# A change to a kernel

A Trainium2 kernel in raw Bass. Each change is traced through the code before it is run; then its result is given, and at the end why.

## The inputs

From the reference program:

~~~python
kernel_name = 'mk_gnn_preln_d1_gnn_r32_a22cc9'
_drawn_inputs = setup_inputs
def setup_inputs(seed: int=0):
    np.random.seed(seed)
    _w = jnp.asarray
    def _rec_inputs():
        import jax
        import jax.numpy as jnp
        _gk = jax.random.key(seed)
        x = -0.000202 + 1 * jax.random.normal(jax.random.fold_in(_gk, 1), (50000, 128), jnp.float32)
        src = jax.random.randint(jax.random.fold_in(_gk, 2), (25000,), 0, 50000, jnp.int32)
        dst = jnp.minimum((50000 * jax.random.uniform(jax.random.fold_in(_gk, 3), (25000,)) ** 2.0).astype(jnp.int32), 49999)
        _o = jnp.argsort(dst, stable=True)
        src = src[_o]
        dst = dst[_o]
        edge_weight = jax.random.uniform(jax.random.fold_in(_gk, 12), (25000,), jnp.float32, 0.0, 0.999998)
        return (x, src, dst, edge_weight)
    x, src, dst, edge_weight = _rec_inputs()
    def _L0_gnn_setup():
        import jax, jax.numpy as jnp
        import numpy as np
        N, E, H = (50000, 25000, 128)
        LN_EPS = 1e-05
        def layer_norm(x, gamma, beta):
            mu = jnp.mean(x, axis=-1, keepdims=True)
            var = jnp.mean((x - mu) ** 2, axis=-1, keepdims=True)
            return (x - mu) * jax.lax.rsqrt(var + LN_EPS) * gamma + beta
        key = jax.random.key(seed)
        ks = jax.random.split(key, 8)
        sc = 1.0 / np.sqrt(2 * H)
        return {'x': jax.random.normal(ks[0], (N, H), dtype=jnp.float32), 'edge_index': jax.random.randint(ks[1], (2, E), 0, N, dtype=jnp.int64), 'edge_weights': jax.random.uniform(ks[2], (E,), dtype=jnp.float32), 'msg_w': jax.random.normal(ks[3], (2 * H, H), dtype=jnp.float32) * sc, 'msg_b': jnp.zeros((H,), jnp.float32), 'msg_g': jnp.ones((H,), jnp.float32), 'msg_beta': jnp.zeros((H,), jnp.float32), 'upd_w': jax.random.normal(ks[4], (2 * H, H), dtype=jnp.float32) * sc, 'upd_b': jnp.zeros((H,), jnp.float32), 'upd_g': jnp.ones((H,), jnp.float32), 'upd_beta': jnp.zeros((H,), jnp.float32), 'gate_w': jax.random.normal(ks[5], (H, 1), dtype=jnp.float32) / np.sqrt(H), 'gate_b': jnp.zeros((1,), jnp.float32)}
    _L0_gnn_all = _L0_gnn_setup()
    _L0_gnn_in = {k: v for k, v in _L0_gnn_all.items() if k in ('msg_w', 'msg_b', 'msg_g', 'msg_beta', 'upd_w', 'upd_b', 'upd_g', 'upd_beta', 'gate_w', 'gate_b')}
    del _L0_gnn_all
    return {'x': x, 'src': src, 'dst': dst, 'edge_weight': edge_weight, 'L0_gnn_msg_w': _L0_gnn_in['msg_w'], 'L0_gnn_msg_b': _L0_gnn_in['msg_b'], 'L0_gnn_msg_g': _L0_gnn_in['msg_g'], 'L0_gnn_msg_beta': _L0_gnn_in['msg_beta'], 'L0_gnn_upd_w': _L0_gnn_in['upd_w'], 'L0_gnn_upd_b': _L0_gnn_in['upd_b'], 'L0_gnn_upd_g': _L0_gnn_in['upd_g'], 'L0_gnn_upd_beta': _L0_gnn_in['upd_beta'], 'L0_gnn_gate_w': _L0_gnn_in['gate_w'], 'L0_gnn_gate_b': _L0_gnn_in['gate_b']}
def setup_inputs(seed=0):
    import zlib
    import numpy as np
    out = dict(_drawn_inputs(seed))
    spreads = {'L0_gnn_msg_b': (0.0, 0.659),
     'L0_gnn_msg_g': (1.0, 0.6),
     'L0_gnn_msg_beta': (0.0, 0.8),
     'L0_gnn_upd_b': (0.0, 0.1),
     'L0_gnn_upd_g': (1.0, 0.2),
     'L0_gnn_upd_beta': (0.0, 0.276)}
    factors = {}
    for name, (base, spread) in spreads.items():
        noise = np.random.default_rng([zlib.crc32(name.encode()), seed]).standard_normal(out[name].shape)
        drawn = base * np.exp(spread * noise) if base else spread * noise
        out[name] = jnp.asarray(drawn.astype(out[name].dtype))
    for name, factor in factors.items():
        out[name] = (out[name] * factor).astype(out[name].dtype)
    return out
~~~

## The kernel

This version passes the check below. Parts that the changes do not touch are left out, as marked.

~~~python
from contextlib import ExitStack
import concourse.bass as bass
from concourse import mybir
N, E, H = 50000, 25000, 128
P = 128
G = 4
NG = -(-N // (P * G))
LAST_BASE = N - P * G
LAST_IN_PM = max(g for g in range(NG) if g % 4 == 2)
J = 196
EG = J // G
EPAD = P * J
FULL = E // J
REST = E - FULL * J
WIDE = 112
RING = 32
EARLY = 5
AHEAD = 8
REFILLED = 36
EPS = 1e-5
ROOT = float(H) ** 0.5
BIAS = 3 * H + 1
FAR = float(1 << 20)
TINY = 1e-30
NO_NODE = 1 << 17
EUN = 8
XS = 8
BORDERS1, VIOLATIONS, FLAG, BORDERS2, MATRICES, WEIGHTS, INDICES = 3, 7, 8, 10, 14, 26, 36
f32, bf16, i32 = mybir.dt.float32, mybir.dt.bfloat16, mybir.dt.int32
u32, u8 = mybir.dt.uint32, mybir.dt.uint8
ALU, ACT, AX = mybir.AluOpType, mybir.ActivationFunctionType, mybir.AxisListType
class Group:
    def __init__(self, at, turn=None, un=0, bases=None):
        self.at, self.turn, self.un, self.bases = at, turn, un, bases
    def back(self, k):
        return Group(self.at - k, self.turn, self.un, self.bases)
    def times(self, c, d=0):
        return c * self.at + d if self.turn is None else self.turn * (c * self.un) + (c * self.at + d)
    def rounds(self, c, d=0, ring=4):
        a = c * (self.at // ring) + d
        return a if self.turn is None else self.turn * (c * self.un // ring) + a
class Steps:
    def __init__(self, sem, per):
        self.sem, self.per, self.eng, self.g, self.n = sem, per, None, None, 0
    def begin(self, eng, g):
        self.eng, self.g, self.n = eng, g, 0
    def mark(self, ins):
        self.n += 1
        assert self.n <= self.per
        ins.then_inc(self.sem, 1)
    def wait(self):
        self.eng.wait_ge(self.sem, self.g.times(self.per, self.n))
    def after(self, eng, g, n=None):
        eng.wait_ge(self.sem, g.times(self.per, self.per if n is None else n))
def run_steps(eng, step, n_groups, skew, lead, un, first=0, beside=None):
    turns = (n_groups - 1 - lead) // un
    stop = lead + turns * un
    for s in range(first, lead):
        step(Group(s))
    with eng.Fori(0, turns) as i:
        bases = {}
        for u in range(un):
            step(Group(lead + u, i, un, bases))
    for s in range(stop, n_groups + skew):
        step(Group(s))
        if beside is not None and s >= n_groups:
            beside(Group(s - n_groups))
def live(g, n_groups):
    return g.turn is not None or 0 <= g.at < n_groups
def beyond(g, n):
    return g.turn is not None or g.at >= n
def build(nc, x, src, dst, edge_weight, msg_w, msg_b, msg_g, msg_beta, upd_w, upd_b, upd_g, upd_beta,
          gate_w, gate_b, out):
    ctx = ExitStack()
    nc.disable_value_cache = True
    with ctx:
        def sb(name, shape, dt=f32):
            return ctx.enter_context(nc.sbuf_tensor(name, shape, dt))
        def sem(name):
            return ctx.enter_context(nc.semaphore(name))
        def sem4(name):
            return [sem(f"{name}{i}") for i in range(4)]
        sums_dram = nc.dram_tensor("running_sums", (EPAD, H), f32).ap()
        sorted_dram = nc.dram_tensor("sorted_edges", (EPAD, 4), i32).ap()
# ... lines 85 to 88 left out
        ht_src = work[:, 8 * G * H:10 * G * H].rearrange("p (a f) -> p a f", a=2)
        t_buf = work[:, 10 * G * H:14 * G * H].rearrange("p (a k h) -> p a k h", a=4, h=H)
        dev_t = work[0:G + 1, 12 * G * H + 2 * H:13 * G * H].rearrange("p (a h) -> p a h", a=2)
        shifts = work[0:G + 1, 13 * G * H:14 * G * H]
        hrow = sb("hrow", [P, 4, G, H])
        acc = sb("acc", [P, 4, G, H])
        at_ = sb("at", [P, 2, G * H])
        xload = sb("xload", [P, XS, G, H])
        junk = sb("junk", [P, 2, G, H], bf16)
        w_all = sb("w_all", [P, 4, H])
# ... lines 99 to 123 left out
        rs = sb("rs", [P, 4, 16])
# ... lines 125 to 137 left out
        grs = sb("grs", [P, 4, G])
# ... lines 139 to 150 left out
        def pre(i, n=J):
            return prep[:, i * (J + 4):i * (J + 4) + n]
# ... lines 153 to 160 left out
        TAIL_SLOT = EG - RING
# ... lines 162 to 170 left out
        pt = ctx.enter_context(nc.psum_tensor("pt", [P, 2, G * H], f32))
        pm = ctx.enter_context(nc.psum_tensor("pm", [P, G, H], f32))
        pa = ctx.enter_context(nc.psum_tensor("pa", [P, G * H], f32))
        py = ctx.enter_context(nc.psum_tensor("py", [P, 2, G, 2 * H], f32))
# ... lines 175 to 195 left out
        s_x = [sem(f"x_loaded{i}") for i in range(XS)]
# ... lines 197 to 202 left out
        def stages(kind, names):
            return {n: Steps(sem(f"{kind}_{n}"), per) for n, per in names.items()}
# ... lines 205 to 219 left out
        nd = stages("node", {"stats": 2, "nb": 1, "gain": 3, "mix": 1, "ln": 1, "rstd": 1, "h": 1, "ht": 1, "post": 1,
                             "flip": 1, "upd": 1, "final": 1,
                             "grs": 1,
                             "devt": 1,
                             "dev": 1,
                             "shift": 1,
# ... lines 226 to 239 left out
        def rows4(v):
            return v.rearrange("p (k h) -> p k h", h=H)
        def slot(g, part, base=None, n=G):
            if g.turn is None:
                a = (g.at % RING) * 2 * G * H + part * G * H
                return rows4(ring[:, a:a + n * H])
            return rows4(ring[:, bass.ds(base + (g.at % EUN * 2 + part) * G * H, n * H)])
        def slot_base(eng, g):
            if g.turn is None:
                return None
            b = g.at // EUN
            if b not in g.bases:
                g.bases[b] = eng.snap(((g.turn + b) % (RING // EUN)) * (EUN * 2 * G * H))
            return g.bases[b]
        def one_mark(L, eng, g, ins):
            L.begin(eng, g)
            L.mark(ins)
        def row_stats(L, g, rows, at):
            for m in range(rows.shape[1]):
                last = nc.vector.bn_stats(st[:, g.at % 4, at + m, :], rows[:, m, :])
            return last
        def aggregate(L, g, n):
            for m in range(n):
                last = nc.vector.bn_aggr(mv[:, (g.at + 1) % 4, m, :], st[:, g.at % 4, m, :])
            L.mark(last)
        def moment(L, g, n, which):
            s4 = (g.at + 1) % 4
            v = st[:, g.at % 4, 0:n, :]
            if which == 0:
                nc.vector.tensor_tensor(mv[:, s4, 0:n, 0], v[:, :, 1], v[:, :, 4], ALU.add)
                nc.vector.tensor_tensor(s_dif[:, 0:n], v[:, :, 1], v[:, :, 4], ALU.subtract)
                L.mark(nc.vector.tensor_tensor(s_var[:, 0:n], v[:, :, 2], v[:, :, 5], ALU.add))
            elif which == 1:
                L.mark(nc.vector.tensor_tensor(s_dif[:, 0:n], s_dif[:, 0:n], s_dif[:, 0:n], ALU.mult))
            else:
                L.mark(nc.vector.scalar_tensor_tensor(mv[:, s4, 0:n, 1], s_dif[:, 0:n], H / 4, s_var[:, 0:n],
                                                      ALU.mult, ALU.add))
        def logs(act, d, s, k, scale=1.0):
            one_mark(d["ln"], act, s, nc.scalar.activation(lnv[:, s.at % 4, 0:k], mv[:, s.at % 4, 0:k, 1], ACT.Ln,
                                                           bias=eps_col[:, :], scale=scale))
        def rstds(act, d, s, k):
            act.wait_ge(d["ln"].sem, s.times(1, 1))
            if d is nd:
                nc.scalar.activation(dev[:, s.at % 4, :], lnv[:, s.at % 4, G:2 * G], ACT.Exp, scale=0.5)
            one_mark(d["rstd"], act, s, nc.scalar.activation(rs[:, s.at % 4, 0:k], lnv[:, s.at % 4, 0:k], ACT.Exp,
                                                             scale=-0.5))
        def minus_mean(dve, d, g, n, factor=-1.0):
            d["rstd"].after(dve, g.back(-1))
            s4 = (g.at + 1) % 4
            one_mark(d["nb"], dve, g, nc.vector.scalar_tensor_tensor(
                nb[:, s4, 0:n], mv[:, s4, 0:n, 0], factor, rs[:, s4, 0:n], ALU.mult, ALU.mult))
        def h_rows(g, dest, rows, at):
            s4 = (g.at + 1) % 4
            for m in range(rows.shape[1]):
                last = nc.scalar.activation(dest[:, m, :], rows[:, m, :], ACT.Relu, bias=nb[:, s4, at + m:at + m + 1],
                                            scale=rs[:, s4, at + m:at + m + 1])
            return last
        def squares(prod, slot, at, n=G, j=0, scale=1.0 / ROOT, width=H, k0=0):
            for k in range(n):
                last = nc.scalar.activation(junk[:, j, k0 + k, 0:width], prod[:, k, 0:width], ACT.Square, scale=scale,
                                            accum_out=mv[:, slot, at + k, 1:2])
            return last
        def post(act, g, slot, at):
            ed["upd"].after(act, g)
            squares(py[:, g.at % 2], slot, at, G, 0, 1.0)
            one_mark(ed["post"], act, g, nc.scalar.activation(ge[:, g.at % 2, :], py[:, g.at % 2, :, H], ACT.Exp,
                                                              scale=-1.0))
        def node_post(act, g, slot, first):
            q = node_q[g.at % 2]
            if first == 0:
                nd["upd"].after(act, g)
            squares(q[:, first:first + 2], slot, G + first, 2, 0, width=H - 1, k0=first)
            if first:
                one_mark(nd["post"], act, g, nc.scalar.activation(ge[:, g.at % 2, :], q[:, :, H - 1], ACT.Exp, scale=-1.0))
        def dev_row(act, g):
            nd["devt"].after(act, g)
            if beyond(g, 2):
                nd["shift"].after(act, g.back(2))
            one_mark(nd["dev"], act, g, nc.scalar.activation(dev_t[0:G, g.at % 2, :], node_d[0:G, 0, :], ACT.Copy))
        def gates(act, g, which):
            L, b = ed["gate"], g.at % 4
            if which == 0:
                ed["post"].after(act, g)
                L.begin(act, g)
                L.mark(nc.scalar.activation(e1[:, b, :], ge[:, g.at % 2, :], ACT.Ln, bias=1.0))
            else:
                L.wait()
                L.mark(nc.scalar.activation(gt[:, b, :], e1[:, b, :], ACT.Exp, scale=-1.0))
        def gated_relu(act, d, g, n=G, first=0, done=True):
            if first == 0:
                d["beta"].after(act, g)
            for k in range(first, n):
                last = nc.scalar.activation(t_buf[:, g.at % 4, k, :], t_buf[:, g.at % 4, k, :], ACT.Relu,
                                            scale=gt[:, g.at % 4, k:k + 1])
            if done:
                one_mark(d["relu"], act, g, last)
        def gain(dve, d, g, which, n=G):
            L, b = d["gain"], g.at % 4
            if which == 0:
                d["post"].after(dve, g)
                L.begin(dve, g)
                L.mark(nc.vector.tensor_scalar(e1[:, b, 0:n], ge[:, g.at % 2, 0:n], 1.0, None, ALU.add))
            elif which == 1:
                L.wait()
                L.mark(nc.vector.reciprocal(gt[:, b, 0:n], e1[:, b, 0:n]))
            else:
                L.wait()
                L.mark(nc.vector.tensor_scalar(omg[:, b, 0:n], gt[:, b, 0:n], -1.0, 1.0, ALU.mult, ALU.add))
        def scaled_gate(dve, g, slot):
            one_mark(nd["grs"], dve, g, nc.vector.tensor_tensor(grs[:, g.at % 4, :], gt[:, g.at % 4, :],
                                                                rs[:, slot, G:2 * G], ALU.mult))
        def rectified(dve, g):
            nd["shift"].after(dve, g)
            nd["grs"].after(dve, g)
            one_mark(nd["t"], dve, g, nc.vector.scalar_tensor_tensor(
                t_buf[:, g.at % 2], node_u[g.at % 4], 0.0, grs[:, g.at % 4, :].unsqueeze(2).to_broadcast([P, G, H]),
                ALU.max, ALU.mult))
        def mix_row(g, k, h, xr, dest):
            return nc.vector.scalar_tensor_tensor(dest[:, k, :], h[:, k, :], omg[:, g.at % 4, k:k + 1], xr[:, k, :],
                                                  ALU.mult, ALU.add)
        def over_rows(v, n=G):
            return v[:, :].unsqueeze(1).to_broadcast([P, n, H])
        def by_std(t, prod, slot, at, row, op=ALU.mult, n=G, before_last=None):
            for k in range(n):
                if k == n - 1 and before_last is not None:
                    before_last()
                last = nc.vector.scalar_tensor_tensor(t[:, k, :], prod[:, k, 0:H], rs[:, slot, at + k:at + k + 1],
                                                      row[:, :], ALU.mult, op)
            return last
        def beta(dve, d, g, t, by, n=G):
            d["gamma"].after(dve, g)
            one_mark(d["beta"], dve, g, nc.vector.tensor_tensor(t, t, over_rows(by, n), ALU.add))
        def final(dve, d, g, dest, term, ready):
            d["mix"].after(dve, g)
            d[ready].after(dve, g)
            one_mark(d["final"], dve, g, nc.vector.tensor_tensor(dest, dest, term, ALU.add))
        block = ctx.enter_context(nc.Block())
        @block.sync
        def _(sp):
# ... lines 379 to 384 left out
            def base(g):
                return LAST_BASE if g.turn is None and g.at == NG - 1 else g.times(P * G)
            def rows(t, g):
                b = base(g)
                v = t[b:b + P * G, :] if g.turn is None else t[bass.ds(b, P * G), :]
                return v.rearrange("(p k) h -> p k h", k=G)
            def node_step(s):
                if live(s, NG):
                    if beyond(s, XS):
                        nd["mix"].after(sp, s.back(XS))
                    sp.dma_start(xload[:, s.at % XS], rows(x, s)).then_inc(s_x[s.at % XS], 16)
                g = s.back(XS)
                if live(g, NG):
                    nd["final"].after(sp, g)
                    if g.turn is None and g.at == NG - 1:
                        q = g.back(1)
                        sp.wait_ge(s_st[q.at % 4], q.rounds(16, 16))
                    sp.dma_start(rows(out, g), o[:, g.at % 4]).then_inc(s_st[g.at % 4], 16)
            for g in range(XS):
# ... lines 404 to 408 left out
            sums_v = sums_dram.rearrange("(p j) h -> p j h", j=J)
            def edge_step(g):
                ed["sum"].after(sp, g)
                c = g.times(G)
                v = sums_v[:, c:c + G, :] if g.turn is None else sums_v[:, bass.ds(c, G), :]
                sp.dma_start(v, acc[:, g.at % 4]).then_inc(s_sums[g.at % 4], 16)
# ... lines 415 to 421 left out
        def _(pool):
# ... lines 423 to 455 left out
            def gather(dest, rows, idx, s):
                pool.indirect_dma_start(out=dest, out_offset=None, in_=rows,
                                        in_offset=bass.IndirectOffsetOnAxis(ap=idx, axis=0),
                                        **(if_tail if rows is x else {})).then_inc(s, 16)
            def scatter(rows, idx, s):
                pool.indirect_dma_start(out=out, out_offset=bass.IndirectOffsetOnAxis(ap=idx, axis=0),
                                        in_=rows, in_offset=None, **if_tail).then_inc(s, 16)
            def gather_src(g, k):
                if k == 0 and g >= 4:
                    pool.wait_ge(s_gsrc[g % 4], G * 16 * (g // 4))
                c = g * G + k
                gather(slot(Group(g), 0)[:, k, :], x, src_i[:, c:c + 1], s_gsrc[g % 4])
            def gather_dst(g, k):
                if k == 0 and g >= 4:
                    pool.wait_ge(s_gdst[g % 4], G * 16 * (g // 4))
                c = g * G + k
                gather(slot(Group(g), 1)[:, k, :], x, gidx[:, c:c + 1], s_gdst[g % 4])
            pool.wait_ge(s_prep, BORDERS2)
            for g in range(EARLY):
# ... lines 475 to 480 left out
            for g in range(NG):
# ... lines 482 to 484 left out
                done = upto
                nd["mix"].after(pool, Group(g))
            for g in range(AHEAD):
                ed["h"].after(pool, Group(g), 1)
                for k in range(G):
                    gather_src(g + RING, k)
# ... lines 491 to 495 left out
            for g in range(EG):
                if g == EG - 2:
                    for i in range(4):
                        pool.wait_ge(s_sums[i], 16 * len(range(i, EG, 4)))
                    gather(tail_f, sums_dram, tidx[:, 2:3], s_tf)
                pool.wait_ge(ed["final"].sem, g + 1)
                for k in range(G):
                    c = g * G + k
# ... lines 504 to 508 left out
                if g == TAIL_SLOT:
                    gather(tail_x, x, tidx[:, 0:1], s_tx)
            pool.wait_ge(tl["final"].sem, 1)
            scatter(tail_o, tidx[:, 1:2], s_to)
            pool.wait_ge(s_to, 16)
        @block.vector
        def _(dve):
            prep_n = [0]
            def link(ins):
                prep_n[0] += 1
                ins.then_inc(s_prep, 1)
                dve.wait_ge(s_prep, prep_n[0])
            nc.vector.memset(src_i[:, :], 0)
            nc.vector.memset(dst_i[:, :], NO_NODE)
            nc.vector.memset(w_f[:, :], 0.0).then_inc(s_memset, 1)
            nc.vector.memset(shifts[:, :], 0.0).then_inc(s_zero, 1)
            nc.vector.memset(cont[:, :], 0.0)
            nc.vector.memset(mv[:, :, :, :], 1.0)
            link(nc.vector.memset(ones_j, 1.0))
            dve.wait_ge(s_dst, 3 * 16)
            dve.wait_ge(s_const, 2)
            def node_step(s):
                g = s.back(4)
                fin, new = live(g, NG), live(s, NG)
                if fin:
                    gain(dve, nd, g, 0)
                if new:
                    dve.wait_ge(s_x[s.at % XS], s.rounds(16, 16, XS))
                    L = nd["stats"]
                    row_stats(L, s, xload[:, s.at % XS, 0:1], 0)
                if fin:
                    gain(dve, nd, g, 1)
                if new:
                    row_stats(L, s, xload[:, s.at % XS, 1:2], 1)
                if fin:
                    gain(dve, nd, g, 2)
                if live(s.back(1), NG):
                    minus_mean(dve, nd, s.back(1), G)
                if fin:
                    nd["rstd"].after(dve, s)
                    scaled_gate(dve, g, s.at % 4)
                if new:
                    L.begin(dve, s)
                if fin:
                    if beyond(g, 4):
                        dve.wait_ge(s_st[g.at % 4], g.rounds(16))
                    nd["gain"].after(dve, g)
                for k in range(G):
                    if fin:
                        if new and k == 2:
                            L.mark(ins)
                        if new and k == G - 1:
                            L.wait()
                        last = mix_row(g, k, hrow[:, g.at % 4], xload[:, g.at % XS], o[:, g.at % 4])
                    if new and k < 2:
                        ins = row_stats(L, s, xload[:, s.at % XS, 2 + k:3 + k], 2 + k)
                if fin:
                    one_mark(nd["mix"], dve, g, last)
                elif new:
                    L.mark(ins)
                    L.wait()
                if new:
                    aggregate(L, s, G)
                if live(s.back(5), NG):
                    rectified(dve, s.back(5))
                f = s.back(6)
                if live(f, NG):
                    final(dve, nd, f, o[:, f.at % 4], t_buf[:, f.at % 2], "t")
            def border_columns():
                link(nc.vector.tensor_copy(dst_f, dst_i[:, :]))
                nc.vector.tensor_scalar(dbf, ones[:, :], dst_f[:, 0:1], None, ALU.mult)
                link(nc.vector.tensor_scalar(dbl, ones[:, :], dst_f[:, J - 1:J], None, ALU.mult))
            border_columns()
            assert prep_n[0] == BORDERS1, prep_n
            nc.vector.tensor_tensor(viol[:, 0:J - 1], dst_f[:, 0:J - 1], dst_f[:, 1:J], ALU.is_gt)
            link(nc.vector.memset(viol[:, J - 1:J], 0.0))
            link(nc.vector.reduce_sum(col[:, 0:1], viol, AX.X))
            dve.wait_ge(s_prep_pe, 1)
            link(nc.vector.scalar_tensor_tensor(scr, pm[:, 0, :], dst_f[:, J - 1:J], below[:, :],
                                                ALU.is_lt, ALU.mult, accum_out=col[:, 1:2]))
# ... lines 589 to 595 left out
            with dve.If(unordered > 0):
                fall = [0]
                def flink(ins, n=None):
                    fall[0] += 1
                    ins.then_inc(s_fall, 1)
                    dve.wait_ge(s_fall, fall[0] if n is None else n)
                nc.vector.memset(keys[:, E:EPAD], float(NO_NODE))
                nc.vector.memset(rec[:, :], 0)
# ... lines 604 to 727 left out
            def edge_step(s):
# ... lines 729 to 739 left out
                if new:
                    dve.wait_ge(s_gsrc[s.at % 4], s.rounds(G * 16, G * 16))
                    at = slot_base(dve, s)
                    L = ed["stats"]
                    row_stats(L, s, slot(s, 0, at), 0)
                if live(s.back(1), EG):
                    minus_mean(dve, ed, s.back(1), 2 * G, -0.5)
                f = s.back(9)
                if live(f, EG):
                    final(dve, ed, f, o[:, f.at % 4], t_buf[:, f.at % 4], "relu")
                q = s.back(3)
                if live(q, EG):
                    if beyond(q, 4):
                        dve.wait_ge(s_sums[q.at % 4], q.rounds(16))
                    ed["rstd"].after(dve, s)
                    one_mark(ed["gamma_m"], dve, q, by_std(acc[:, q.at % 4], pm, s.at % 4, 2 * G, be_msg, ALU.add))
                if fin:
                    if beyond(g, 4):
                        dve.wait_ge(s_scat[g.at % 4], g.rounds(16 * G))
                    else:
                        dve.wait_ge(s_st[g.at], 16 * len(range(g.at, NG, 4)))
                    ed["rstd"].after(dve, s)
                    one_mark(ed["gamma"], dve, g, by_std(t_buf[:, g.at % 4], py[:, g.at % 2], s.at % 4, 3 * G, g_upd))
                    beta(dve, ed, g, t_buf[:, g.at % 4], be_upd)
                if new:
                    L.begin(dve, s)
                    dve.wait_ge(s_gdst[s.at % 4], s.rounds(G * 16, G * 16))
                    L.mark(row_stats(L, s, slot(s, 1, at), G))
                if live(q, EG):
                    weights = cw[:, q.at % 4, G:2 * G]
                    ed["cw"].after(dve, q)
                    ed["gamma_m"].after(dve, q)
                    one_mark(ed["msgw"], dve, q, nc.vector.scalar_tensor_tensor(
                        acc[:, q.at % 4], acc[:, q.at % 4], 0.0, weights.unsqueeze(2).to_broadcast([P, G, H]),
                        ALU.max, ALU.mult))
                if fin:
                    ed["rest"].after(dve, g)
                    fat = slot_base(dve, g)
                if summing:
                    ed["msgw"].after(dve, m)
                    before = acc[:, (m.at - 1) % 4, G - 1, :]
                    S = ed["sum"]
                    S.begin(dve, m)
                for k in range(G):
                    if summing:
                        if k:
                            S.wait()
                        S.mark(nc.vector.scalar_tensor_tensor(acc[:, m.at % 4, k, :], before, cw[:, m.at % 4, k:k + 1],
                                                              acc[:, m.at % 4, k, :], ALU.mult, ALU.add))
                        before = acc[:, m.at % 4, k, :]
                    if fin:
                        last = mix_row(g, k, h_dst[:, (g.at + NG) % XS], slot(g, 1, fat), o[:, g.at % 4])
                    if new and k in (0, 2):
                        L.wait()
                        moment(L, s, 2 * G, k // 2)
                if fin:
                    one_mark(ed["mix"], dve, g, last)
                if new:
                    L.wait()
                    moment(L, s, 2 * G, 2)
            run_steps(dve, node_step, NG, 6, 9, 8, first=4, beside=edge_step)
            z = Group(0)
            tx, th = tail_x.unsqueeze(1), tail_h.unsqueeze(1)
            def tail_step(s):
                L = tl["stats"]
                if s.at == 1:
                    dve.wait_ge(s_tx, 16)
                    L.begin(dve, z)
                    L.mark(nc.vector.bn_stats(tail_st[:, :], tail_x))
                elif s.at == 2:
                    L.wait()
                    L.mark(nc.vector.bn_aggr(tail_mv[:, 0, :], tail_st[:, :]))
                elif s.at == 4:
                    tl["rstd"].after(dve, z)
                    one_mark(tl["nb"], dve, z, nc.vector.scalar_tensor_tensor(
                        tail_nb[:, :], tail_mv[:, 0, 0:1], -1.0, tail_rs[:, 0:1], ALU.mult, ALU.mult))
            run_steps(dve, edge_step, EG, 9, 2 * EUN, EUN, first=6, beside=tail_step)
            tl["msg"].after(dve, z)
            dve.wait_ge(s_tf, 16)
            one_mark(tl["sum"], dve, z, nc.vector.tensor_tensor(tail_a, pm[:, 0, :], tail_f, ALU.add))
            for k in range(3):
                gain(dve, tl, z, k, 1)
            tl["gain"].after(dve, z)
            one_mark(tl["mix"], dve, z, mix_row(z, 0, th, tx, tail_o.unsqueeze(1)))
            ed["final"].after(dve, Group(EG - 1))
            dve.wait_ge(tl["rstd"].sem, 2)
            one_mark(tl["gamma"], dve, z, nc.vector.scalar_tensor_tensor(
                t_buf[:, 0, 0, :], py[:, 0, 0, 0:H], tail_rs[:, 1:2], g_upd[:, :], ALU.mult, ALU.mult))
            beta(dve, tl, z, t_buf[:, 0, 0:1], be_upd, 1)
            final(dve, tl, z, tail_o.unsqueeze(1), t_buf[:, 0, 0:1], "relu")
        @block.scalar
        def _(act):
# ... lines 832 to 841 left out
            act.wait_ge(s_zero, 1)
            for k in range(G):
                act.dma_start(shifts[k:k + 1, k * H:(k + 1) * H], upd_beta.rearrange("(a h) -> a h", a=1)
                              ).then_inc(s_w, 16)
            nc.scalar.preload_act_table_set("natural_log_exp_and_others")
            act.wait_ge(s_prep, BORDERS1)
            def evacuate(d, g, dest, source, func, stage, flip):
                d[flip].after(act, g)
                one_mark(d[stage], act, g, nc.scalar.activation(dest, source, func))
            def node_step(s):
                if live(s.back(1), NG):
                    nd["stats"].after(act, s.back(1))
                if live(s.back(4), NG):
                    nd["post"].after(act, s.back(4))
                logs(act, nd, s, 2 * G)
                p = s.back(3)
                if live(p, NG):
                    node_post(act, p, (s.at + 1) % 4, 0)
                rstds(act, nd, s, 2 * G)
                if live(p, NG):
                    node_post(act, p, (s.at + 1) % 4, 2)
                g = s.back(2)
                if live(g, NG):
                    evacuate(nd, g, ht_dst[:, g.at % 4, :], pt[:, 0, :], ACT.Copy, "ht", "flip")
                if live(s.back(4), NG):
                    dev_row(act, s.back(4))
                g = s.back(1)
                if live(g, NG):
                    nd["nb"].after(act, g)
                    one_mark(nd["h"], act, g, h_rows(g, hrow[:, g.at % 4], xload[:, g.at % XS], 0))
            def edge_step(s):
                if live(s.back(1), EG):
                    ed["stats"].after(act, s.back(1))
                if live(s.back(7), EG):
                    ed["post"].after(act, s.back(7))
                if live(s.back(3), EG):
                    ed["square_m"].after(act, s.back(3))
                logs(act, ed, s, 4 * G, 1.0 / H)
                g = s.back(2)
                if live(g, EG):
                    ed["flip"].after(act, g)
                    nc.scalar.activation(ht_src[:, g.at % 2, :], pt[:, 0, :], ACT.Copy)
                rstds(act, ed, s, 4 * G)
                if live(g, EG):
                    one_mark(ed["ht"], act, g, nc.scalar.activation(ht_dst[:, (g.at + NG) % 4, :], pt[:, 1, :], ACT.Copy))
                g = s.back(5)
                if live(g, EG):
                    evacuate(ed, g, at_[:, g.at % 2, :], pa[:, :], ACT.Copy, "at", "aflip")
                if live(s.back(8), EG):
                    ed["gate"].after(act, s.back(8))
                    gated_relu(act, ed, s.back(8))
                if live(s.back(6), EG):
                    post(act, s.back(6), (s.at + 1) % 4, 3 * G)
                g = s.back(1)
                if live(g, EG):
                    ed["nb"].after(act, g)
                    at = slot_base(act, g)
                    H_ = ed["h"]
                    H_.begin(act, g)
                    H_.mark(h_rows(g, hrow[:, (g.at + NG) % 4], slot(g, 0, at), 0))
                if live(s.back(6), EG):
                    gates(act, s.back(6), 0)
                if live(g, EG):
                    H_.mark(h_rows(g, h_dst[:, (g.at + NG) % XS], slot(g, 1, at), G))
                if live(s.back(6), EG):
                    gates(act, s.back(6), 1)
                if live(s.back(2), EG):
                    ed["msg"].after(act, s.back(2))
                    one_mark(ed["square_m"], act, s.back(2), squares(pm, (s.at + 1) % 4, 2 * G, G, 1, 1.0))
            run_steps(act, node_step, NG, 4, 9, 8, beside=edge_step)
            z = Group(0)
            def tail_std(n):
                nc.scalar.activation(tail_ln[:, n:n + 1], tail_mv[:, n, 1:2], ACT.Ln, bias=eps_col[:, :]
                                     ).then_inc(tl["ln"].sem, 1)
                act.wait_ge(tl["ln"].sem, n + 1)
                nc.scalar.activation(tail_rs[:, n:n + 1], tail_ln[:, n:n + 1], ACT.Exp, scale=-0.5
                                     ).then_inc(tl["rstd"].sem, 1)
            def tail_step(s):
                if s.at == 3:
                    tl["stats"].after(act, z)
                    tail_std(0)
                elif s.at == 5:
                    tl["nb"].after(act, z)
                    one_mark(tl["h"], act, z, nc.scalar.activation(tail_h, tail_x, ACT.Relu, bias=tail_nb[:, :],
                                                                   scale=tail_rs[:, 0:1]))
            run_steps(act, edge_step, EG, 8, 2 * EUN, EUN, first=4, beside=tail_step)
            evacuate(tl, z, ht_dst[:, 0, 0:H], pt[:, 0, 0:H], ACT.Copy, "ht", "flip")
            evacuate(tl, z, at_[:, 1, 0:H], pa[:, 0:H], ACT.Copy, "at", "aflip")
            tl["upd"].after(act, z)
            nc.scalar.activation(junk[:, 0, 0, :], py[:, 0, 0, 0:H], ACT.Square, scale=float(H) ** -0.5,
                                 accum_out=tail_mv[:, 1, 1:2])
            one_mark(tl["post"], act, z, nc.scalar.activation(ge[:, 0, 0:1], py[:, 0, 0:1, H], ACT.Exp, scale=-1.0))
            tl["post"].after(act, z)
            tail_std(1)
            gated_relu(act, tl, z, 1)
        @block.tensor
        def _(pe):
            def flip(dest, rows):
                for k in range(rows.shape[1]):
                    last = nc.tensor.transpose(dest[:, k * H:(k + 1) * H], rows[:, k, :], ident[:, :])
                return last
            def put_bias(dest, lo, hi):
                n = dest.shape[1]
                nc.tensor.matmul(dest, ones3[:, :], bias3[:, lo:hi].unsqueeze(1).to_broadcast([3, n, hi - lo]),
                                 start=True, stop=False)
            def spread(dest, column_spread):
                return nc.tensor.matmul(dest, column_spread, ident[:, :], start=True, stop=True)
# ... lines 949 to 954 left out
            spread(pm[:, 0, :], dbf)
            spread(pm[:, 1, :], dbl).then_inc(s_prep_pe, 1)
            pe.wait_ge(s_prep, MATRICES)
            nc.tensor.matmul(pm[:, 2, 0:1], carry_m[:, :], col[:, 9:10], start=True, stop=True)
            nc.tensor.matmul(pm[:, 2, 1:2], m2, col[:, 10:11], start=True, stop=True).then_inc(s_prep_pe, 1)
            def node_step(s):
                g = s.back(2)
                if live(g, NG):
                    nd["h"].after(pe, g)
                    if beyond(g, 1):
                        nd["ht"].after(pe, g.back(1))
                    one_mark(nd["flip"], pe, g, flip(pt[:, 0, :], hrow[:, g.at % 4]))
                v = s.back(4)
                if live(v, NG):
                    nd["rstd"].after(pe, s)
                    if beyond(v, 1):
                        nd["dev"].after(pe, v.back(1))
                    one_mark(nd["devt"], pe, v, nc.tensor.transpose(node_d[0:G, 0, :], dev[:, s.at % 4, :], ident[:, :]))
                v = s.back(5)
                if live(v, NG):
                    nd["dev"].after(pe, v)
                    one_mark(nd["shift"], pe, v, nc.tensor.matmul(node_u[v.at % 4], dev_t[:, v.at % 2, :], rows4(shifts),
                                                                  start=False, stop=True))
                if live(g, NG):
                    nd["ht"].after(pe, g)
                    if beyond(g, 4):
                        nd["t"].after(pe, g.back(4))
                    for k in range(G):
                        nc.tensor.matmul(node_u[g.at % 4][:, k, :], ht_dst[:, g.at % 4, k * H:(k + 1) * H], w_n,
                                         start=k == 0, stop=False)
                    if beyond(g, 2):
                        nd["post"].after(pe, g.back(2))
                    q = node_q[g.at % 2]
                    put_bias(q, 2 * H + 1, BIAS)
                    for k in range(G):
                        last = nc.tensor.matmul(q[:, k, :], ht_dst[:, g.at % 4, k * H:(k + 1) * H], w_q[:, :],
                                                start=False, stop=k == G - 1)
                    one_mark(nd["upd"], pe, g, last)
            def edge_step(s):
                g = s.back(5)
                if live(g, EG):
# ... lines 996 to 998 left out
                if live(g, EG):
                    ed["ht"].after(pe, g)
                    if beyond(g, 1):
                        ed["gamma_m"].after(pe, g.back(1))
                    else:
                        nd["t"].after(pe, Group(LAST_IN_PM))
                    put_bias(pm[:, :, :], 0, H)
                    for k in range(G):
# ... lines 1007 to 1012 left out
                if live(g, EG):
                    if beyond(g, 2):
                        ed["gamma"].after(pe, g.back(2))
                    else:
                        nd["t"].after(pe, Group(NG - 1))
                    ed["at"].after(pe, g)
                    for k in range(0, G, 2):
                        put_bias(py[:, g.at % 2, k:k + 2, 0:H + 1], H, 2 * H + 1)
                    for k in range(G):
                        nc.tensor.matmul(py[:, g.at % 2, k, 0:H], at_[:, g.at % 2, k * H:(k + 1) * H], w_all[:, 3, :],
                                         start=False, stop=False)
                        last = nc.tensor.matmul(py[:, g.at % 2, k, 0:H + 1], ht_dst[:, (g.at + NG) % 4, k * H:(k + 1) * H],
                                                w_u1[:, :], start=False, stop=k % 2 == 1)
                    one_mark(ed["upd"], pe, g, last)
                g = s.back(1)
                if live(g, EG):
                    ed["h"].after(pe, g)
                    if not beyond(g, 1):
                        nd["post"].after(pe, Group(NG - 1))
                    flip(pt[:, 0, :], hrow[:, (g.at + NG) % 4])
                    one_mark(ed["flip"], pe, g, flip(pt[:, 1, :], h_dst[:, (g.at + NG) % XS]))
            node_step(Group(0))
            node_step(Group(1))
            pe.wait_ge(s_b3, 2 * 16)
            pe.wait_ge(s_prep, WEIGHTS)
            run_steps(pe, node_step, NG, 5, 9, 8, first=2, beside=edge_step)
            run_steps(pe, edge_step, EG, 5, 2 * EUN, EUN, first=5)
            z = Group(0)
            nc.tensor.matmul(pm[:, 0, :], carry_m[:, :], acc[:, (EG - 1) % 4, G - 1, :], start=True, stop=True
                             ).then_inc(tl["msg"].sem, 1)
            tl["h"].after(pe, z)
            nc.tensor.transpose(pt[:, 0, 0:H], tail_h, ident[:, :]).then_inc(tl["flip"].sem, 1)
            pe.wait_ge(tl["sum"].sem, 1)
            nc.tensor.transpose(pa[:, 0:H], tail_a, ident[:, :]).then_inc(tl["aflip"].sem, 1)
            tl["ht"].after(pe, z)
            tl["at"].after(pe, z)
            put_bias(py[:, 0, 0:1, 0:H + 1], H, 2 * H + 1)
            nc.tensor.matmul(py[:, 0, 0, 0:H], at_[:, 1, 0:H], w_all[:, 3, :], start=False, stop=False)
            nc.tensor.matmul(py[:, 0, 0, 0:H + 1], ht_dst[:, 0, 0:H], w_u1[:, :], start=False, stop=True
                             ).then_inc(tl["upd"].sem, 1)
INPUTS = ["x", "src", "dst", "edge_weight"] + ["L0_gnn_" + n for n in (
    "msg_w", "msg_b", "msg_g", "msg_beta", "upd_w", "upd_b", "upd_g", "upd_beta", "gate_w", "gate_b")]
def kernel(**inputs):
# ... lines 1056 to 1060 left out
    for name in INPUTS:
        a = np.ascontiguousarray(inputs[name])
        arrays[f"in_{name}"] = a
        args.append(nc.dram_tensor(f"in_{name}", a.shape, mybir.dt.from_np(a.dtype), kind="ExternalInput").ap())
    out = nc.dram_tensor("out", (N, H), f32, kind="ExternalOutput").ap()
# ... lines 1066 to 1069 left out
~~~

## The check

Each version is built for the chip and then run in the instruction-level simulator with its race detector on. The run must end, and the outputs must be finite and agree with the reference within bounds. A version can fail by a data race, a semaphore race, a deadlock, NaN or inf, wrong values, a read of memory that it has not written, or a refusal by the build. The simulator fills memory that was never written with NaN and refuses most reads of bytes that still belong to an earlier tile.

## Change 1, to the kernel above

~~~diff
--- before.py
+++ after.py
@@ -20,6 +20,7 @@
 EPS = 1e-5
 ROOT = float(H) ** 0.5
 BIAS = 3 * H + 1
+LAG = 2
 FAR = float(1 << 20)
 TINY = 1e-30
 NO_NODE = 1 << 17
@@ -52,7 +53,7 @@
         self.eng.wait_ge(self.sem, self.g.times(self.per, self.n))
     def after(self, eng, g, n=None):
         eng.wait_ge(self.sem, g.times(self.per, self.per if n is None else n))
-def run_steps(eng, step, n_groups, skew, lead, un, first=0, beside=None):
+def run_steps(eng, step, n_groups, skew, lead, un, first=0, beside=None, lag=0):
     turns = (n_groups - 1 - lead) // un
     stop = lead + turns * un
     for s in range(first, lead):
@@ -63,8 +64,8 @@
             step(Group(lead + u, i, un, bases))
     for s in range(stop, n_groups + skew):
         step(Group(s))
-        if beside is not None and s >= n_groups:
-            beside(Group(s - n_groups))
+        if beside is not None and s >= n_groups + lag:
+            beside(Group(s - n_groups - lag))
 def live(g, n_groups):
     return g.turn is not None or 0 <= g.at < n_groups
 def beyond(g, n):
@@ -528,52 +529,41 @@
             dve.wait_ge(s_dst, 3 * 16)
             dve.wait_ge(s_const, 2)
             def node_step(s):
-                g = s.back(4)
+                g, v = s.back(4), s.back(5)
                 fin, new = live(g, NG), live(s, NG)
+                L = nd["stats"]
+                if new:
+                    dve.wait_ge(s_x[s.at % XS], s.rounds(16, 16, XS))
+                    row_stats(L, s, xload[:, s.at % XS, 0:2], 0)
+                if live(s.back(1), NG):
+                    minus_mean(dve, nd, s.back(1), G)
+                if live(v, NG):
+                    nd["rstd"].after(dve, s)
+                    scaled_gate(dve, v, s.at % 4)
+                f = s.back(7)
+                if live(f, NG):
+                    final(dve, nd, f, o[:, f.at % 4], t_buf[:, f.at % 2], "t")
+                if new:
+                    L.begin(dve, s)
+                    L.mark(row_stats(L, s, xload[:, s.at % XS, 2:4], 2))
                 if fin:
                     gain(dve, nd, g, 0)
+                if live(s.back(6), NG):
+                    rectified(dve, s.back(6))
                 if new:
-                    dve.wait_ge(s_x[s.at % XS], s.rounds(16, 16, XS))
-                    L = nd["stats"]
-                    row_stats(L, s, xload[:, s.at % XS, 0:1], 0)
+                    L.wait()
                 if fin:
                     gain(dve, nd, g, 1)
                 if new:
-                    row_stats(L, s, xload[:, s.at % XS, 1:2], 1)
+                    aggregate(L, s, G)
                 if fin:
                     gain(dve, nd, g, 2)
-                if live(s.back(1), NG):
-                    minus_mean(dve, nd, s.back(1), G)
-                if fin:
-                    nd["rstd"].after(dve, s)
-                    scaled_gate(dve, g, s.at % 4)
-                if new:
-                    L.begin(dve, s)
-                if fin:
                     if beyond(g, 4):
                         dve.wait_ge(s_st[g.at % 4], g.rounds(16))
                     nd["gain"].after(dve, g)
-                for k in range(G):
-                    if fin:
-                        if new and k == 2:
-                            L.mark(ins)
-                        if new and k == G - 1:
-                            L.wait()
+                    for k in range(G):
                         last = mix_row(g, k, hrow[:, g.at % 4], xload[:, g.at % XS], o[:, g.at % 4])
-                    if new and k < 2:
-                        ins = row_stats(L, s, xload[:, s.at % XS, 2 + k:3 + k], 2 + k)
-                if fin:
                     one_mark(nd["mix"], dve, g, last)
-                elif new:
-                    L.mark(ins)
-                    L.wait()
-                if new:
-                    aggregate(L, s, G)
-                if live(s.back(5), NG):
-                    rectified(dve, s.back(5))
-                f = s.back(6)
-                if live(f, NG):
-                    final(dve, nd, f, o[:, f.at % 4], t_buf[:, f.at % 2], "t")
             def border_columns():
                 link(nc.vector.tensor_copy(dst_f, dst_i[:, :]))
                 nc.vector.tensor_scalar(dbf, ones[:, :], dst_f[:, 0:1], None, ALU.mult)
@@ -797,7 +787,7 @@
                 if new:
                     L.wait()
                     moment(L, s, 2 * G, 2)
-            run_steps(dve, node_step, NG, 6, 9, 8, first=4, beside=edge_step)
+            run_steps(dve, node_step, NG, 7, 9, 8, first=4, beside=edge_step, lag=LAG)
             z = Group(0)
             tx, th = tail_x.unsqueeze(1), tail_h.unsqueeze(1)
             def tail_step(s):
@@ -813,7 +803,7 @@
                     tl["rstd"].after(dve, z)
                     one_mark(tl["nb"], dve, z, nc.vector.scalar_tensor_tensor(
                         tail_nb[:, :], tail_mv[:, 0, 0:1], -1.0, tail_rs[:, 0:1], ALU.mult, ALU.mult))
-            run_steps(dve, edge_step, EG, 9, 2 * EUN, EUN, first=6, beside=tail_step)
+            run_steps(dve, edge_step, EG, 9, 2 * EUN, EUN, first=7 - LAG, beside=tail_step)
             tl["msg"].after(dve, z)
             dve.wait_ge(s_tf, 16)
             one_mark(tl["sum"], dve, z, nc.vector.tensor_tensor(tail_a, pm[:, 0, :], tail_f, ALU.add))
@@ -851,10 +841,10 @@
             def node_step(s):
                 if live(s.back(1), NG):
                     nd["stats"].after(act, s.back(1))
-                if live(s.back(4), NG):
-                    nd["post"].after(act, s.back(4))
+                if live(s.back(5), NG):
+                    nd["post"].after(act, s.back(5))
                 logs(act, nd, s, 2 * G)
-                p = s.back(3)
+                p = s.back(4)
                 if live(p, NG):
                     node_post(act, p, (s.at + 1) % 4, 0)
                 rstds(act, nd, s, 2 * G)
@@ -863,8 +853,8 @@
                 g = s.back(2)
                 if live(g, NG):
                     evacuate(nd, g, ht_dst[:, g.at % 4, :], pt[:, 0, :], ACT.Copy, "ht", "flip")
-                if live(s.back(4), NG):
-                    dev_row(act, s.back(4))
+                if live(s.back(5), NG):
+                    dev_row(act, s.back(5))
                 g = s.back(1)
                 if live(g, NG):
                     nd["nb"].after(act, g)
@@ -908,7 +898,7 @@
                 if live(s.back(2), EG):
                     ed["msg"].after(act, s.back(2))
                     one_mark(ed["square_m"], act, s.back(2), squares(pm, (s.at + 1) % 4, 2 * G, G, 1, 1.0))
-            run_steps(act, node_step, NG, 4, 9, 8, beside=edge_step)
+            run_steps(act, node_step, NG, 5, 9, 8, beside=edge_step, lag=LAG)
             z = Group(0)
             def tail_std(n):
                 nc.scalar.activation(tail_ln[:, n:n + 1], tail_mv[:, n, 1:2], ACT.Ln, bias=eps_col[:, :]
@@ -924,7 +914,7 @@
                     tl["nb"].after(act, z)
                     one_mark(tl["h"], act, z, nc.scalar.activation(tail_h, tail_x, ACT.Relu, bias=tail_nb[:, :],
                                                                    scale=tail_rs[:, 0:1]))
-            run_steps(act, edge_step, EG, 8, 2 * EUN, EUN, first=4, beside=tail_step)
+            run_steps(act, edge_step, EG, 8, 2 * EUN, EUN, first=5 - LAG, beside=tail_step)
             evacuate(tl, z, ht_dst[:, 0, 0:H], pt[:, 0, 0:H], ACT.Copy, "ht", "flip")
             evacuate(tl, z, at_[:, 1, 0:H], pa[:, 0:H], ACT.Copy, "at", "aflip")
             tl["upd"].after(act, z)
@@ -964,17 +954,18 @@
                     if beyond(g, 1):
                         nd["ht"].after(pe, g.back(1))
                     one_mark(nd["flip"], pe, g, flip(pt[:, 0, :], hrow[:, g.at % 4]))
-                v = s.back(4)
+                v = s.back(5)
                 if live(v, NG):
                     nd["rstd"].after(pe, s)
                     if beyond(v, 1):
                         nd["dev"].after(pe, v.back(1))
                     one_mark(nd["devt"], pe, v, nc.tensor.transpose(node_d[0:G, 0, :], dev[:, s.at % 4, :], ident[:, :]))
-                v = s.back(5)
+                v = s.back(6)
                 if live(v, NG):
                     nd["dev"].after(pe, v)
                     one_mark(nd["shift"], pe, v, nc.tensor.matmul(node_u[v.at % 4], dev_t[:, v.at % 2, :], rows4(shifts),
                                                                   start=False, stop=True))
+                g = s.back(3)
                 if live(g, NG):
                     nd["ht"].after(pe, g)
                     if beyond(g, 4):
@@ -1031,12 +1022,12 @@
                         nd["post"].after(pe, Group(NG - 1))
                     flip(pt[:, 0, :], hrow[:, (g.at + NG) % 4])
                     one_mark(ed["flip"], pe, g, flip(pt[:, 1, :], h_dst[:, (g.at + NG) % XS]))
-            node_step(Group(0))
-            node_step(Group(1))
+            for g in range(3):
+                node_step(Group(g))
             pe.wait_ge(s_b3, 2 * 16)
             pe.wait_ge(s_prep, WEIGHTS)
-            run_steps(pe, node_step, NG, 5, 9, 8, first=2, beside=edge_step)
-            run_steps(pe, edge_step, EG, 5, 2 * EUN, EUN, first=5)
+            run_steps(pe, node_step, NG, 6, 9, 8, first=3, beside=edge_step, lag=LAG)
+            run_steps(pe, edge_step, EG, 5, 2 * EUN, EUN, first=6 - LAG)
             z = Group(0)
             nc.tensor.matmul(pm[:, 0, :], carry_m[:, :], acc[:, (EG - 1) % 4, G - 1, :], start=True, stop=True
                              ).then_inc(tl["msg"].sem, 1)
~~~

### Trace

Step 1. Hunks in diff order.
- Constant `LAG = 2`. `run_steps` gains `lag`: `beside` gets group `s - n_groups - lag`.
- DVE `node_step` reordered: `scaled_gate` moves from g+4 to g+5, `rectified` from g+5 to g+6, `final` from g+6 to g+7. Touches `st`, `mv`, `nb`, `grs`, `gt`, `omg`, `ge`, `o`, `t_buf`, `rs`.
- DVE calls: skew 7, `lag=LAG`, edge `first=7 - LAG`.
- ACT `node_step`: the post wait becomes `back(5)`, `node_post` runs at p+4, `dev_row` at g+5. Touches `mv`, `lnv`, `rs`, `ge`, `junk`, `dev_t`.
- ACT calls: skew 5, lag, edge `first=5 - LAG`.
- PE `node_step`: devt at g+5, shift at g+6, the `node_u`/`node_q` matmuls at g+3.
- PE calls: three steps up front, skew 6, lag, edge `first=6 - LAG`.

Step 2. Are edge steps skipped or doubled? NG = ceil(50000/512) = 98, EG = 49. ACT node steps end at s = 102, so beside gives k = 0, 1, 2, and `first` = 3. DVE ends at 104: k = 0..4, `first` = 5. PE ends at 103: k = 0..3, `first` = 4. All continue without a gap. The Fori part uses lead 9, un 8: turns = (98-1-9)//8 = 11, stop = 97. Parity of the slots is kept since un is a multiple of 8.

Step 3. Does the node pipeline deadlock in steady state, say at step s? DVE waits for x(s), and `minus_mean` waits for rstd(s). ACT reaches rstds(s) after `node_post(s-4, 0)`, which needs upd(s-4), a PE step s-1 product. That PE step needs ht(s-4) (ACT s-2), t(s-8) (DVE step s-2), post(s-6) (ACT s-2), dev(s-7) (ACT s-2) and rstd(s-1). All are earlier. ACT's flip(s-2) needs PE step s, whose first wait is h(s-2), ACT s-1. `dev_row(s-5)` needs devt(s-5), PE step s after rstd(s), already issued. DVE `gain(s-4, 0)` needs post(s-4), ACT step s. `rectified(s-6)` needs shift(s-6), PE step s, whose dev(s-6) is ACT step s-1. No cycle.

Step 4. Does the later `final` starve a store? mix(s-4) needs the store of s-8, whose final is at DVE step s-1. SP issues load s before storing s-8, and that load needs mix(s-8), DVE step s-4. This closes.

Step 5. Do the node statistics match their slots? Group p's squares go to `mv[:, (p+5)%4, G..]`, logs of step p+5 reads `mv[:, s.at % 4]`, and `scaled_gate(v = s-5)` reads `rs[:, s.at % 4]`. They match. `gt[v%4]` was computed in DVE step v+4, with `nd["gain"].after` closing that step, and is rewritten only after step v+8 begins. `t_buf[v%2]` is written at v+6 and read by final at v+7, before rectified(v+2) at v+8.

Step 6. Is `ge` overwritten too early in the drain, where stats waits end? ACT step 100 writes `ge[0]` for p = 96; the last reader is gain(94, 0), DVE step 98. upd(96) needs t(92), `rectified` in DVE step 98, issued after gain(94, 0). For p = 97, t(93) in DVE step 99 does the same after gain(95, 0). Ordered.

Step 7. Do node and edge rings collide in the overlap? Both kinds use the same `mv`, `lnv` and `rs` with four slots. Before, node step 98+k ran beside edge step k: slots (k+2)%4 and k%4, two apart. Now node step 100+k runs beside edge step k: 100 is a multiple of 4, so both use slot k%4 for reads and (k+1)%4 for `mv` writes. The question is whether waits separate them.

Step 8. `rs[:, 1]`, with s = 101 and k = 1. ACT node step 101 runs `rstds(act, nd, s, 2 * G)`, writing `rs[:, 1, 0:8]`. DVE node step 101 has v = 96: `nd["rstd"].after(dve, s)`, then `scaled_gate` reads `rs[:, slot, G:2 * G]`, that is `rs[:, 1, 4:8]`. ACT then enters edge step 1 and `rstds(act, ed, s, 4 * G)` writes `rs[:, 1, 0:16]`.

What could hold ACT until the DVE read is done? The rest of ACT step 101: node_post(97), already past upd(97), which PE issues in step 100 after t(93), DVE step 99; `dev_row(96)`, waiting for devt(96), PE step 101, needing rstd(101) and dev(95), and shift(94), PE step 100. Group s-2 = 99 and s-1 = 100 are not live, so no ht or nb wait. Edge step 1 waits for `ed["stats"]` of group 0, marked in DVE edge step 0, which is before DVE node step 101. `ed["post"]`, `ed["square_m"]` are not live. The `ed["ln"]` wait is ACT's own. No wait names grs(96) or anything DVE issues later. The read and the overwrite are on different engines with nothing between them.

Step 9. `mv[:, 1]` likewise. ACT node step 100 puts group 96's squares in `mv[:, 1, 4:8, 1]`; ACT node step 101 reads `mv[:, 1, 0:8, 1]` in `logs`. DVE edge step 0 writes `mv[:, 1, 0:8, 1]` by `moment(L, s, 2 * G, 2)`. Before it, DVE node step 100 waits for rstd(100) and post(96), so the squares have been written, but ACT's logs of step 101 is not awaited; edge step 0's printed waits are s_gsrc, s_gdst and its own stats. If the moment lands first, group 96 takes an edge variance as its own. A few lines at the head of the DVE edge step are omitted; they concern this step's setup and nothing printed shows such a wait. Step 8 does not rest on them, because a wait of DVE there cannot make ACT wait for a read in DVE's subsequent step 101.

Step 10. Could engine order help? The Trainium skill's "Architecture — The Big Picture" page says engines run in parallel and synchronise only through semaphores, and that unsynchronised access to the same memory is a real hazard. In-order queues order only one engine's own work, so the pair in step 8 stays open.

Step 11. Remaining places. Edge msg(0) at PE k = 2 waits for t(94), DVE step 100; upd(0) at PE step 5 waits for t(97), DVE step 103, fed by shift(97) in PE step 103, which precedes it. No hang. `hrow[(0+98)%4]` is slot 2, last mixed for group 94 in DVE step 98, before nb(0). `h_dst` slot 2 belonged to group 90, long finished. New operands keep their shapes and engines, so no build refusal is visible.

Step 12. Ranking. The `rs` slot 1 read against the edge overwrite is unordered on every schedule; the `mv` slot 1 pair is a second one. Wrong values depend on timing and are weaker as a first failure. Since the race detector is on, the forecast is a data race in the node-to-edge overlap around s = 100 to 101.

Verdict before the run: it fails with a data race (chance of passing: 4 in 100).

### Result

The version failed with a data race.

~~~text
RaceCondition: Single-core race (core 0)
WRITE(rs) without proper synchronization with prior op READ(rs) which is DVE instruction #1926, but this WRITE is only synchronized with DVE instructions through #1909.
Prior Instruction I-2508 : DVE TensorTensor wait:S[node_rstd]>=101 out=[dt.float32@grs_set+12:[[16, 128], [1, 4]]] in=[dt.float32@gt_set+12:[[16, 128], [1, 4]], dt.float32@rs_set+4:[[64, 128], [1, 4]]] op=AluOpType.mult  update:S[node_grs]++1
Current Instruction I-6558 : ACT Activation wait:S[edge_ln]>=1 out=[dt.float32@rs_set:[[64, 128], [1, 16]]] in=[dt.float32@lnv_set:[[64, 128], [1, 16]], 0, -0.5, 0] func=ActivationFunctionType.Exp  update:S[edge_rstd]++1
~~~

## Trying a fix

Step 8 found this fault; the message shows it one step earlier: `node_rstd`>=101 is DVE node step 100, `rs_set+4` with `grs_set+12` is slot 0 and group 95, and `edge_ln`>=1 is ACT edge step 0. `LAG = 2` gives both kinds one slot; step 9's `mv` pair shares that cause.

~~~diff
--- before.py
+++ after.py
@@ -21,5 +21,5 @@
 ROOT = float(H) ** 0.5
 BIAS = 3 * H + 1
-LAG = 2
+LAG = 4
 FAR = float(1 << 20)
 TINY = 1e-30
@@ -867,4 +867,6 @@
                 if live(s.back(3), EG):
                     ed["square_m"].after(act, s.back(3))
+                if not beyond(s, 1):
+                    nd["grs"].after(act, Group(NG - 1))
                 logs(act, ed, s, 4 * G, 1.0 / H)
                 g = s.back(2)
~~~

ACT's first edge step now waits for `grs` of group 97, so every node read of `rs` precedes its overwrite. With `LAG = 4`, DVE node step 102 awaits `rstd` 102 before edge step 0 writes `mv`, covering the second pair. Edge loops resume at 3, 1 and 2 without gaps. DVE step 102 needs nothing from an ACT edge step, so no cycle appears. Left-out DVE and PE edge lines, with their shared buffers, are the remaining risk. Chance of passing: 86 in 100.

The patched version passed the check.

The run confirms that the read of `rs` and the edge write are now ordered; it did not run on a chip. The patch cures the fault with more order than needed: a wait for group 95, NG - 3, would do at `LAG = 4`. Neither hunk was run alone; by the code `LAG = 4` without the wait leaves this pair open, so the shared slot is not its whole cause. Edge steps run beside the node drain fall from three to one on ACT, five to three on DVE and four to two on PE.

## Why change 1 failed

The rule that decides is in the Trainium skill's architecture page: engines synchronise only through semaphores. The passing kernel ran edge step k beside node step 98 + k, so the earlier reader of slot k%4 was two node steps back, behind nb(97) for k = 0 and 1 and `ed["stats"]` afterwards. In change 1 the reader of slot 0 is in DVE node step 100, while the waits that ACT has passed before edge step 0 reach DVE only through t(92), `rectified` in step 98, which by a count of the printed calls is the message's #1909. With `LAG = 4` and no added wait they would reach t(93), in step 99, still before that read. A chip has the same unordered pair, so harm is possible there; not run.

The trace in hindsight. The forecast before the change was run was right, and by the real cause. Steps 7 and 8 decided it. Step 8 worked one step later than the report, with s = 101, k = 1, slot 1 and group 96; its own pair is likely but was not reported. Step 9's `mv` slot 1 pair was not reported either and stays open for the failing version. In the patched version DVE's node step 102 waits for rstd(102) before edge step 0, which follows ACT's logs of step 101. Step 9 leaned on the omitted head of DVE's `edge_step`, and step 11's msg(0) timing on omitted PE lines.

To carry over. When a change shifts how two pipelines that share a ring of slots overlap, recompute the slot index of each at every overlapping step, starting from the first, and name the wait that orders each old reader or writer on another engine before the new writer, even where that old access lies several steps back.
